# A change to a kernel

A Trainium2 kernel in raw Bass. Each change is traced through the code before it is run; then its result is given, and at the end why.

## The inputs

The reference program's inputs, by name, type and shape:

~~~text
x: float32 [32, 64, 128]
ctx_1024: float32 [32, 64, 128]
L0_xattn_Wq: float32 [128, 128]
L0_xattn_bq: float32 [128]
L0_xattn_Wk: float32 [128, 128]
L0_xattn_bk: float32 [128]
L0_xattn_Wv: float32 [128, 128]
L0_xattn_bv: float32 [128]
L0_xattn_Wo: float32 [128, 128]
L0_xattn_bo: float32 [128]
L0_ffn_w_gate: float32 [128, 8]
L0_ffn_w_g: float32 [8, 128, 176]
L0_ffn_w_u: float32 [8, 128, 176]
L0_ffn_w_d: float32 [8, 176, 128]
L1_xattn_Wq: float32 [128, 128]
L1_xattn_bq: float32 [128]
L1_xattn_Wk: float32 [128, 128]
L1_xattn_bk: float32 [128]
L1_xattn_Wv: float32 [128, 128]
L1_xattn_bv: float32 [128]
L1_xattn_Wo: float32 [128, 128]
L1_xattn_bo: float32 [128]
L1_ffn_gate_w: float32 [128, 8]
L1_ffn_W1: float32 [8, 128, 512]
L1_ffn_b1: float32 [8, 512]
L1_ffn_W2: float32 [8, 512, 128]
L1_ffn_b2: float32 [8, 128]
~~~

## The kernel

This version passes the check below. Parts that the changes do not touch are left out, as marked.

~~~python
import itertools
from contextlib import ExitStack
import numpy as np
import concourse.bass as bass
from concourse import mybir
F32 = mybir.dt.float32
F16 = mybir.dt.float16
BF16 = mybir.dt.bfloat16
U32 = mybir.dt.uint32
ALU = mybir.AluOpType
ACT = mybir.ActivationFunctionType
AX = mybir.AxisListType
P = 128
SEQ = 64
PER_TILE = P // SEQ
D = 128
HEADS = 16
HD = D // HEADS
# ... lines 19 to 23 left out
EXPERTS = 8
# ... lines 25 to 34 left out
WSCALE = 1024.0
ASCALE = 16.0
ROW = D + 4
SLOTS = 2048
ST = 256
MT = 23
LOADS = 4
OUTS = 8
# ... lines 43 to 49 stand in the diff
def build(nc, a, out):
    tokens = a["x"].shape[0] * a["x"].shape[1]
    TILES = tokens // P
    GROUPS = TILES // G
    GT = G * P
    with ExitStack() as ctx:
# ... lines 56 to 71 left out
        iota8 = sb("iota8", [P, EXPERTS], F32)
# ... lines 73 to 91 left out
        b2_rows = sb("b2_rows", [P, EXPERTS, D], F16)
# ... lines 93 to 111 left out
        wg, wu, wd = (w0_flat[:, 2 * HID0 * n:2 * HID0 * (n + 1)].rearrange("p (i f) -> p i f", i=2) for n in range(3))
# ... lines 113 to 121 left out
        b2_raw = q_T[0:33, :, :].rearrange("p i n -> p (i n)").bitcast(F32)[:, 0:EXPERTS * D].rearrange("p (e d) -> p e d", e=EXPERTS)
        b2_hi = q_T[0:33, 1, 0:EXPERTS * D].rearrange("p (e d) -> p e d", e=EXPERTS)
# ... lines 124 to 146 left out
        m_T = carve([2, P], BF16)
# ... lines 148 to 156 left out
        act_f = carve([4, GT], F32)
        gated = carve([4, GT], F32)
        hid = carve([4, 2, GT], F16)
        combT = carve([tokens], F16)
        fx = carve([GROUPS, G * P], F32)
        xTa = carve([2, tokens], F16)
# ... lines 163 to 166 left out
        top_i = carve([TILES, 8], F32).bitcast(U32)
        top_f = carve([TILES, 2], F32)
        diff = carve([TILES], F32)
        prob = carve([TILES, 2], F32)
        one_hot = carve([2, TILES, EXPERTS], F32)
        comb = carve([TILES, EXPERTS], F32)
        comb_words = used[0]
        comb16 = carve([TILES, P], F16)
# ... lines 175 to 180 left out
        place = carve([TILES, 2], F32).bitcast(U32)
# ... lines 182 to 195 left out
                                            fx[:, 2:4, :].rearrange("p g (m h d) -> p (g m) h d", m=2, h=2)) for n in range(4)]
        ps = ctx.enter_context(nc.psum_tensor("ps", [P, 8, 512], F32))
        half_bank = [ps[:, b, :].bitcast(F16) for b in range(8)]
# ... lines 199 to 205 stand in the diff
        A = sems("s_half s_ps mx mh ml mt_ps mt fold ex p_ps p_hi p_f p_lo p_lop o_ps rd on ot_ps ot y_ps res", "_a")
        F = [sems("xh xt_ps xt_hi lg_ps lg top idx ex pr up act hi lo down "
                  + ("xd xt_lo oh cb c16 ct_ps ct_a ct_d res t1 gt", "a16 rk_ps rk bs place tbl b1_ps b1 slots_ps xs_hi xs_lo gate y "
                     "tok nm wq sc ld0 ld1 ld2 ld3 so0 so1 so2 so3 so4 so5 so6 so7 sum0 sum1 sum2 sum3 add")[l], f"_f{l}") for l in range(2)]
        LD = [F[1][f"ld{n}"] for n in range(LOADS)]
        SO = [F[1][f"so{n}"] for n in range(OUTS)]
        SUM = [F[1][f"sum{n}"] for n in range(GROUPS)]
        sorted_rows = nc.dram_tensor("sorted_rows", (EXPERTS * SLOTS + ST, ROW), U32).ap()
        expert_sums = nc.dram_tensor("expert_sums", (2 * SLOTS + MT * ST, D), F32).ap()
        w_in = [a["L0_ffn_w_g"].rearrange("e d m -> d e m"), a["L0_ffn_w_u"].rearrange("e d m -> d e m"),
                a["L0_ffn_w_d"].rearrange("e m d -> (e m) d").rearrange("(j p) d -> p j d", p=P)]
        w_out = [wg, wu, wd]
# ... lines 218 to 227 left out
        def alive(t):
            return not isinstance(t, int) or 0 <= t < TILES
        def part_chosen(t):
            return next((p for p, (t0, t1) in enumerate(SORT_PARTS) if t == t1 + 2), None)
# ... lines 232 to 324 left out
        def _(act):
# ... lines 326 to 328 left out
            def weights_high(l):
                act.wait_ge(s["wt_ps"], l + 1)
                nc.scalar.activation(wq32[:, l, :], ps[:, 6, 0:P], ACT.Copy, scale=ASCALE).then_inc(s["wt_hi"], 1)
                nc.scalar.activation(wo32[:, l, :], ps[:, 6, 3 * P:4 * P], ACT.Copy, scale=ASCALE).then_inc(s["wt_hi"], 1)
                nc.scalar.activation(wT[:, 0, 4 * l + 1:4 * l + 4, :], ps[:, 6, P:4 * P].rearrange("p (a b) -> p a b", a=3),
                                     ACT.Copy, scale=ASCALE).then_inc(s["wt_hi"], 1)
# ... lines 335 to 339 left out
            def values_high(l, j):
                act.wait_ge(KV["v_ps"], 2 * GROUPS * l + j + 1)
                for h2 in range(2):
                    hi, lo, f = value_parts(j, h2)
                    nc.scalar.activation(hi, f, ACT.Copy).then_inc(KV["v_hi"], 1)
            def turned_queries(l, g):
# ... lines 346 to 348 left out
                nc.scalar.activation(xT32[:, g % 2, :], ps[:, 6, :], ACT.Copy).then_inc(KV["xt"], 1)
# ... lines 350 to 354 left out
            def split_high(n):
                c, r = n // 2, slice(n % 2 * HID0 // 2, (n % 2 + 1) * HID0 // 2)
                act.wait_ge(s["ch0_in"], 16 * 3)
                nc.scalar.activation(w_out[c][:, 0, r], w_stage0[c][:, r], ACT.Copy, scale=WSCALE).then_inc(s["ch_hi"], 1)
            def attention(l):
                q = A
                def step(t):
                    T = TILES * l + t
                    if l == 1 and t == -3:
                        values_high(1, 6)
                        values_high(1, 7)
                    if alive(t + 1):
                        act.wait_ge(q["p_ps"], 2 * T + 3)
# ... lines 368 to 381 stand in the diff
                        nc.scalar.activation(oT[:, (t - 1) % 2, :], ps[:, 7, 0:P], ACT.Copy).then_inc(q["ot"], 1)
                    if l == 1 and alive(t - 3):
                        turned_rows(t - 3)
                    if alive(t + 2):
                        for h in range(2):
                            act.wait_ge(q["fold"], 2 * T + 5 + h)
                            positive_wait(act, q["p_ps"], 2 * T + 1 + h)
                            nc.scalar.activation(probs[:, t % 2, h * HALF:(h + 1) * HALF], ps[:, 2 * (t % 2) + h, :], ACT.Exp,
                                                 scale=float(HD) ** -0.5 / ASCALE ** 2).then_inc(q["ex"], 1)
                    if alive(t + 1):
                        positive_wait(act, q["p_lop"], T)
                        nc.scalar.activation(p_f[:, (t + 1) % 2, :], ps[:, 5, :], ACT.Copy).then_inc(q["p_f"], 1)
                    if l == 1 and alive(t - 2):
# ... lines 395 to 404 left out
            def rows_normalise(j):
                act.wait_ge(F[1]["nm"], j + 1)
                nc.scalar.activation(rows32[:, j, 0:D], x[:, j, :], ACT.Identity, bias=shift[:, j:j + 1], scale=rstd[:, j:j + 1]).then_inc(F[1]["xh"], 1)
            def turned_rows(j):
# ... lines 409 to 411 left out
                nc.scalar.activation(xT_now[:, j % 2, :], ps[:, 6, 3 * P:4 * P], ACT.Copy).then_inc(q["xt_hi"], 1)
            def routing_high(q, p):
                t0, t1 = PARTS[p]
                act.wait_ge(q["xt_ps"], p + 1)
                nc.scalar.activation(xTa[:, 0, t0 * P:t1 * P], ps[:, part_bank[p], 0:(t1 - t0) * P], ACT.Copy).then_inc(q["xt_hi"], 1)
            def sort_rows():
                q = F[1]
                for t in range(TILES + 1, TILES + 4):
                    if alive(t - 2):
                        rows_normalise(t - 2)
                    if alive(t - 3):
                        turned_rows(t - 3)
# ... lines 424 to 431 stand in the diff
                nc.scalar.activation(prob[:, :, 1], diff, ACT.Exp).then_inc(q["ex"], 1)
                nc.scalar.activation(act_warm[:, l:l + 1], minus_half[:, :], ACT.Silu)
                act.wait_ge(q["ct_ps"], 2)
                nc.scalar.activation(combT[:, tokens // 2:tokens], half_bank[7], ACT.Copy).then_inc(q["ct_a"], 1)
            def experts0():
                q = F[0]
                for n in range(N0 + 1):
                    if n < N0:
                        act.wait_ge(q["up"], n + 1)
                        positive_wait(act, q["gt"], n - 3)
                        nc.scalar.activation(act_f[:, n % 4, :], ps[:, n % 2, :], ACT.Silu, scale=1 / WSCALE).then_inc(q["act"], 1)
                    if n >= 1:
                        act.wait_ge(q["gt"], n)
                        positive_wait(act, q["down"], n - 4)
                        nc.scalar.activation(hid[:, (n - 1) % 4, 0, :], gated[:, (n - 1) % 4, :], ACT.Copy).then_inc(q["hi"], 1)
                    if n % K0 in CHUNK_STEPS:
                        c = 4 * (n // K0) + CHUNK_STEPS.index(n % K0)
                        act.wait_ge((s["ch_in0"], s["ch_in1"])[c % 2], 16 * (c // 2 + 1))
                        nc.scalar.activation(w12[:, 0, c, :], w_stage[:, c % 2, :], ACT.Copy, scale=WSCALE).then_inc(s["ch_hi"], 1)
            def experts1():
                q = F[1]
                def slots_high(j):
                    act.wait_ge(q["slots_ps"], j + 1)
                    positive_wait(act, q["up"], 2 * j - 2)
                    nc.scalar.activation(xs_T[:, j % 2, 0, :], ps[:, 4 + j % 2, 0:ST], ACT.Copy).then_inc(q["xs_hi"], 1)
                def weigh(j):
                    act.wait_ge(q["down"], j + 1)
                    positive_wait(act, SO[j % OUTS], 32 * (j // OUTS))
                    nc.scalar.activation(ys[j % OUTS], ps[:, 6 + j % 2, 0:ST].rearrange("p (h d) -> p h d", h=2), ACT.Copy,
                                         scale=1 / WSCALE).then_inc(q["y"], 1)
                act.wait_ge(q["b1_ps"], 1)
                nc.scalar.activation(b1_now[:, :, :], ps[:, 3, 0:STEPS1 * MT].rearrange("p (f j) -> p f j", f=STEPS1), ACT.Copy).then_inc(q["b1"], 1)
                slots_high(0)
                slots_high(1)
                act.wait_ge(q["b1"], 1)
                for j in range(MT):
                    for u in range(2):
                        n = 2 * j + u
                        act.wait_ge(q["up"], n + 1)
                        positive_wait(act, q["lo"], n - 3)
                        for f in range(2):
                            nc.scalar.activation(act_f[:, n % 4, f * ST:(f + 1) * ST], ps[:, n % 4, f * ST:(f + 1) * ST], ACT.Gelu,
                                                 bias=b1_now[:, 2 * u + f, j:j + 1], scale=1 / WSCALE).then_inc(q["act"], 1)
# ... lines 475 to 486 left out
                for g in range(GROUPS):
                    act.wait_ge(SUM[g], 32)
                    for t in range(G * g, G * g + G):
                        nc.scalar.activation(sums[:, 1, t, :], sums[:, 1, t, :], ACT.Copy, scale=prob[:, t, 1:2]).then_inc(q["wq"], 1)
            weights_high(0)
            act.wait_ge(s["col_ps"], 1)
            nc.scalar.activation(cols[:, :], ps[:, 5, 0:P], ACT.Copy)
            nc.scalar.activation(bias16[:, :], ps[:, 5, N_B1:N_B1 + 6], ACT.Copy, scale=ASCALE).then_inc(s["cols"], 1)
            act.wait_ge(s["cols"], 1)
            act.wait_ge(s["zero"], 3)
            def context_high(g):
                act.wait_ge(s["ct_ps"], g + 1)
                nc.scalar.activation(ctx_T[:, 0, g * GT:(g + 1) * GT], ps[:, g % 2, :], ACT.Copy).then_inc(s["ct_hi"], 1)
# ... lines 500 to 530 left out
        def _(pool):
# ... lines 532 to 538 left out
            def rstds(t, width, n, slot=0):
# ... lines 540 to 543 left out
                nc.gpsimd.tensor_tensor(rstd[:, bass.ds(t, width)], mv[:, bass.ds(t, width), 1:2].rearrange("p a o -> p (a o)"),
                                        minus_half[:, 0:1].broadcast_to([P, width]), ALU.pow).then_inc(s["rs"], width)
            def row_normalise(l, t):
                pool.wait_ge(s["rs"], 2 * l * TILES + G * (t // G + 1))
                nc.gpsimd.tensor_scalar(fx[:, row_slot(l, t // G), (t % G) * P:(t % G + 1) * P], x[:, t, :], mv[:, t, 0:1], rstd[:, t:t + 1],
                                        ALU.subtract, ALU.mult).then_inc(KV["xh"], 1)
# ... lines 550 to 553 left out
            def attention(l):
                q = A
                def step(t):
                    T = TILES * l + t
                    if l == 1 and alive(t - 2):
                        j = t - 2
                        pool.wait_ge(s["ag"], j + 3 * TILES + 1)
                        nc.gpsimd.tensor_tensor(rstd[:, j:j + 1], mv[:, j, 1:2], minus_half[:, 0:1], ALU.pow).then_inc(s["rs"], 1)
                    if l == 0 and alive(t - 2):
                        j = t - 2
                        rstds(j, 1, j + TILES, j % 2)
                        if j < POOL_ROWS:
                            pool.wait_ge(s["rs"], j + (2 * l + 1) * TILES + 1)
                            nc.gpsimd.tensor_scalar(rows_now[j // G][:, j % G * P:(j % G + 1) * P], x[:, j, :], mv[:, j, 0:1], rstd[:, j:j + 1],
                                                    ALU.subtract, ALU.mult).then_inc(F[l]["xh"], 1)
                    if alive(t + 3):
                        v = (t + 3) % 2
                        pool.wait_ge(q["mx"], 2 * T + 8)
                        positive_wait(pool, q["mt_ps"], T + 2)
# ... lines 573 to 577 left out
                    if alive(t + 1):
# ... lines 579 to 588 left out
            def scatter(t):
                q = F[1]
                if t == 0:
                    pool.wait_ge(q["tok"], 1)
                pool.wait_ge(q["place"], next(p for p, (t0, t1) in enumerate(SORT_PARTS) if t0 <= t < t1) + 1)
                pool.wait_ge(q["xh"], t + 1)
                for c in range(2):
# ... lines 596 to 606 stand in the diff
            pool.wait_ge(s["zero"], 4)
            pool.wait_ge(s["ones"], 2)
            for g in range(GROUPS):
# ... lines 610 to 618 stand in the diff
                                        ALU.subtract).then_inc(q["lo"], 1)
                g, k = divmod(n - 6, STEPS0)
                if g >= 1 and k == 0:
                    rstds(G * (g - 1), G, G * (g - 1) + 2 * TILES)
# ... lines 623 to 627 left out
            pool.wait_ge(s["init"], 16 * (5 + FILLS + 1))
# ... lines 629 to 633 left out
            for j in range(MT):
                pool.wait_ge(q["gate"], j + 1)
# ... lines 636 to 640 left out
        def _(dve):
# ... lines 642 to 654 left out
            def weights_low(l):
                dve.wait_ge(s["wt_hi"], 3 * l + 3)
                nc.vector.scalar_tensor_tensor(wT[:, 1, 4 * l + 1:4 * l + 4, :].rearrange("p a b -> p (a b)"), ps[:, 6, P:4 * P], ASCALE,
                                               wT[:, 0, 4 * l + 1:4 * l + 4, :].rearrange("p a b -> p (a b)"),
                                               ALU.mult, ALU.subtract).then_inc(s["wt_lo"], 1)
            def value_bias_columns():
                for l in range(2):
                    nc.vector.tensor_copy(bv_cols[:, l, 0, 0:64:32], bias16[:, 3 * l + 2:3 * l + 3].broadcast_to([P, 2])).then_inc(s["bv"], 1)
                dve.wait_ge(s["bv"], 2)
                for l in range(2):
                    nc.vector.tensor_tensor(bv_cols[:, l, 1, 0:64:32], bias16[:, 3 * l + 2:3 * l + 3].broadcast_to([P, 2]), bv_cols[:, l, 0, 0:64:32],
# ... lines 666 to 713 left out
            def attention(l):
# ... lines 715 to 717 left out
                def statistics(t):
                    dve.wait_ge(q["res"], TILES * l + t + 1)
# ... lines 720 to 729 left out
                def row_shift(t):
                    dve.wait_ge(s["rs"], t + 3 * TILES + 1)
                    nc.vector.scalar_tensor_tensor(shift[:, t:t + 1], mv_now[:, t % 2, 0:1], -1.0, rstd[:, t:t + 1],
                                                   ALU.mult, ALU.mult).then_inc(F[1]["nm"], 1)
                def step(t):
# ... lines 735 to 743 left out
                    if alive(t - 1):
# ... lines 745 to 749 left out
                        for b in range(PER_TILE):
                            rows = slice(64 * b, 64 * b + 64)
                            nc.vector.tensor_tensor(
                                o_n[rows, u, :].rearrange("p (a h v) -> p a h v", h=2, v=HD), o[rows, :, b, :, 0:HD],
                                rden[rows, u, :].rearrange("p (a h o) -> p a h o", h=2, o=1).broadcast_to([64, PAIRS, 2, HD]),
                                ALU.mult).then_inc(q["on"], 1)
# ... lines 756 to 759 left out
                    if alive(t + 1):
                        dve.wait_ge(q["p_hi"], 2 * T + 3)
                        positive_wait(dve, q["o_ps"], T)
                        nc.vector.tensor_tensor(pT[:, (t + 1) % 2, 1, 0:4, :].rearrange("p a b -> p (a b)"), ps[:, 4, :],
                                                pT[:, (t + 1) % 2, 0, 0:4, :].rearrange("p a b -> p (a b)"), ALU.subtract).then_inc(q["p_lo"], 1)
                    if alive(t - 2):
# ... lines 766 to 774 stand in the diff
                        rank(F[l], 0)
                    if l == 0 and t == TILES:
                        rank(F[l], 2)
                    if alive(t + 3):
# ... lines 779 to 784 left out
                    if alive(t - 1):
                        dve.wait_ge(q["y_ps"], T)
                        nc.vector.scalar_tensor_tensor(x[:, t - 1, :], ps[:, 7, P:2 * P], inv, x[:, t - 1, :], ALU.mult, ALU.add).then_inc(q["res"], 1)
                    if l == 1 and alive(t - 2):
# ... lines 789 to 808 left out
            def choose(i):
                q = F[1]
                t0, t1 = SORT_PARTS[i]
                r, n = slice(t0, t1), t1 - t0
                c = 320 + EXPERTS * (t0 % 4)
                dve.wait_ge(q["lg_ps"], t1)
                nc.vector.tensor_copy(logits[:, r, :], ps[:, 7, c:c + n * EXPERTS].rearrange("p (t e) -> p t e", e=EXPERTS)).then_inc(q["lg"], 1)
                dve.wait_ge(q["lg"], i + 1)
                for t in range(t0, t1):
                    nc.vector.max(top_v[:, t, :], logits[:, t, :]).then_inc(q["top"], 1)
                for t in range(t0, t1):
                    dve.wait_ge(q["top"], t + 1)
                    nc.vector.max_index(top_i[:, t, :], top_v[:, t, :], logits[:, t, :]).then_inc(q["idx"], 1)
                dve.wait_ge(q["idx"], t1)
                nc.vector.tensor_copy(rows32[:, r, D:D + 2], top_i[:, r, 0:2]).then_inc(q["rk"], 1)
                dve.wait_ge(q["rk"], next(rank_steps))
                nc.vector.tensor_tensor(pick[:, r, :, :], iota8[:, :].unsqueeze(1).unsqueeze(1).broadcast_to([P, n, 2, EXPERTS]),
                                        rows32[:, r, D:D + 2].unsqueeze(3).broadcast_to([P, n, 2, EXPERTS]), ALU.is_equal).then_inc(q["rk"], 1)
                dve.wait_ge(q["rk"], next(rank_steps))
                nc.vector.tensor_tensor(chosen16[:, r, :], pick[:, r, 0, :], pick[:, r, 1, :], ALU.add).then_inc(q["a16"], 1)
            def locate(i):
                q = F[1]
                t0, t1 = SORT_PARTS[i]
# ... lines 832 to 836 left out
                nc.vector.tensor_tensor(bases[:, (i + 1) % 2, :], ps[:, 7, 384:392], base, ALU.add).then_inc(q["bs"], 1)
# ... lines 838 to 840 left out
                dve.wait_ge(q["rk"], next(rank_steps))
                with nc.allow_low_precision(reason="row numbers, whole and below 2 ** 15"):
                    nc.vector.tensor_reduce(place[:, r, :], picked[:, 0:n, :, :], axis=AX.X, op=ALU.add).then_inc(q["place"], 1)
                dve.wait_ge(q["place"], i + 1)
                dve.wait_ge(q["bs"], i + 1)
            def sort_rows():
# ... lines 847 to 857 left out
                nc.vector.tensor_tensor(prob[:, :, 1], prob[:, :, 1], prob[:, :, 0], ALU.mult).then_inc(q["pr"], 1)
            def tile_table(q):
                over_e = lambda ap: ap.unsqueeze(1).broadcast_to([P, MT, EXPERTS])
                over_t = lambda ap: ap.unsqueeze(2).broadcast_to([P, MT, EXPERTS])
                nc.vector.tensor_tensor(counts, bases[:, len(SORT_PARTS) % 2, :], first_row, ALU.subtract).then_inc(q["rk"], 1)
                dve.wait_ge(q["rk"], next(rank_steps))
                nc.vector.tensor_tensor(spans, counts.unsqueeze(2).broadcast_to([P, EXPERTS, 8]),
                                        multiples.unsqueeze(1).broadcast_to([P, EXPERTS, 8]), ALU.is_gt).then_inc(q["rk"], 1)
                dve.wait_ge(q["rk"], next(rank_steps))
                nc.vector.tensor_reduce(tiles_of, spans, axis=AX.X, op=ALU.add).then_inc(q["rk"], 1)
                dve.wait_ge(q["rk"], next(rank_steps))
                nc.vector.tensor_tensor(spans, upto, tiles_of.unsqueeze(1).broadcast_to([P, EXPERTS, EXPERTS]), ALU.mult).then_inc(q["rk"], 1)
                dve.wait_ge(q["rk"], next(rank_steps))
                nc.vector.tensor_reduce(ends, spans, axis=AX.X, op=ALU.add).then_inc(q["rk"], 1)
                dve.wait_ge(q["rk"], next(rank_steps))
                nc.vector.tensor_tensor(passed, over_t(tile_id), over_e(ends), ALU.is_ge).then_inc(q["rk"], 1)
                dve.wait_ge(q["rk"], next(rank_steps))
                nc.vector.tensor_reduce(tile_e, passed, axis=AX.X, op=ALU.add).then_inc(q["rk"], 1)
                dve.wait_ge(q["rk"], next(rank_steps))
                nc.vector.tensor_scalar(expert_i, tile_e, EXPERTS - 1.0, None, ALU.min).then_inc(q["tbl"], 1)
                nc.vector.tensor_tensor(weighed, passed, over_e(tiles_of), ALU.mult).then_inc(q["rk"], 1)
                dve.wait_ge(q["rk"], next(rank_steps))
                nc.vector.tensor_reduce(tile_n, weighed, axis=AX.X, op=ALU.add).then_inc(q["rk"], 1)
                dve.wait_ge(q["rk"], next(rank_steps))
                nc.vector.scalar_tensor_tensor(tile_n, tile_n, -float(ST), tile_first, ALU.mult, ALU.add).then_inc(q["rk"], 1)
                dve.wait_ge(q["rk"], next(rank_steps))
                nc.vector.scalar_tensor_tensor(tile_row, tile_e, float(SLOTS), tile_n, ALU.mult, ALU.add).then_inc(q["rk"], 1)
                dve.wait_ge(q["rk"], next(rank_steps))
                nc.vector.tensor_scalar(row_i, tile_row, float(EXPERTS * SLOTS), None, ALU.min).then_inc(q["tbl"], 1)
                nc.vector.tensor_scalar(own_e, tile_e, EXPERTS - 1.0, lane, ALU.min, ALU.is_equal).then_inc(q["tbl"], 1)
            def chunk0_low(n):
                c, r = n // 2, slice(n % 2 * HID0 // 2, (n % 2 + 1) * HID0 // 2)
                dve.wait_ge(s["ch_hi"], n + 1)
                nc.vector.scalar_tensor_tensor(w_out[c][:, 1, r], w_stage0[c][:, r], WSCALE, w_out[c][:, 0, r],
# ... lines 892 to 898 stand in the diff
                rank(q, 3)
# ... lines 900 to 912 stand in the diff
                nc.vector.reciprocal(prob[:, :, 0], diff).then_inc(q["pr"], 1)
                dve.wait_ge(q["pr"], 3)
                nc.vector.tensor_tensor(prob[:, :, 1], prob[:, :, 1], prob[:, :, 0], ALU.mult).then_inc(q["pr"], 1)
                dve.wait_ge(q["pr"], 4)
                dve.wait_ge(q["oh"], 2)
                for c in range(2):
                    nc.vector.tensor_tensor(one_hot[:, c, :, :], one_hot[:, c, :, :],
                                            prob[:, :, c:c + 1].broadcast_to([P, TILES, EXPERTS]), ALU.mult).then_inc(q["oh"], 1)
# ... lines 921 to 929 stand in the diff
                nc.vector.tensor_copy(combT[:, 0:tokens // 2], half_bank[6]).then_inc(q["ct_d"], 1)
            def normalise(l, t):
                dve.wait_ge(s["rs"], t + (1 + (2 * l + 1) * TILES))
                nc.vector.tensor_scalar(rows_now[t // G][:, t % G * P:(t % G + 1) * P], x[:, t, :], mv[:, t, 0:1], rstd[:, t:t + 1],
                                        ALU.subtract, ALU.mult).then_inc(F[l]["xd"], 1)
            def rank(q, p):
                t0, t1 = PARTS[p]
                dve.wait_ge(q["lg_ps"], p + 1)
                nc.vector.tensor_scalar(logits[:, t0:t1, :], ps[:, part_bank[p], 0:(t1 - t0) * EXPERTS].rearrange("p (t e) -> p t e", e=EXPERTS),
                                        1 / WSCALE, None, ALU.mult).then_inc(q["lg"], 1)
                dve.wait_ge(q["lg"], p + 1)
                for t in range(t0, t1):
                    nc.vector.max(top_v[:, t, :], logits[:, t, :]).then_inc(q["top"], 1)
                for t in range(t0, t1):
                    dve.wait_ge(q["top"], t + 1)
                    nc.vector.max_index(top_i[:, t, :], top_v[:, t, :], logits[:, t, :]).then_inc(q["idx"], 1)
            def low(q, p):
                t0, t1 = PARTS[p]
                dve.wait_ge(q["xt_hi"], p + 1)
                nc.vector.tensor_tensor(xTa[:, 1, t0 * P:t1 * P], ps[:, part_bank[p], 0:(t1 - t0) * P], xTa[:, 0, t0 * P:t1 * P],
                                        ALU.subtract).then_inc(q["xt_lo"], 1)
            def experts0():
                q = F[0]
                nc.vector.memset(wait_carrier[:, :], 0.0).then_inc(q["res"], 1)
                for n in range(N0):
                    dve.wait_ge(q["act"], n + 1)
                    nc.vector.scalar_tensor_tensor(act_f[:, n % 4, :], ps[:, 2 + n % 2, :], 1 / WSCALE, act_f[:, n % 4, :],
                                                   ALU.mult, ALU.mult).then_inc(q["t1"], 1)
                    dve.wait_ge(q["t1"], n + 1)
                    positive_wait(dve, q["lo"], n - 3)
                    nc.vector.tensor_tensor(gated[:, n % 4, :], ps[:, 4 + n % 2, :], act_f[:, n % 4, :], ALU.mult).then_inc(q["gt"], 1)
                    for h in range(2):
                        if (n - h) % K0 in CHUNK_STEPS:
                            c = 4 * ((n - h) // K0) + CHUNK_STEPS.index((n - h) % K0)
                            dve.wait_ge(s["ch_hi"], PIECES + c + 1)
                            r = slice(h * M1, (h + 1) * M1)
                            nc.vector.scalar_tensor_tensor(w12[:, 1, c, r], w_stage[:, c % 2, r], WSCALE, w12[:, 0, c, r],
                                                           ALU.mult, ALU.subtract).then_inc(s["ch_lo"], 1)
                    if n > STEPS0 and (n - 4) % STEPS0 == 0:
                        residual0(n // STEPS0 - 1)
            def residual0(g):
                q = F[0]
                dve.wait_ge(q["down"], STEPS0 * (g + 1))
                nc.vector.scalar_tensor_tensor(
                    x[:, G * g:G * g + G, :].rearrange("p t d -> p (t d)"), ps[:, 6 + g % 2, :], 1 / WSCALE,
                    x[:, G * g:G * g + G, :].rearrange("p t d -> p (t d)"), ALU.mult, ALU.add).then_inc(q["res"], 1)
                n = 2 * TILES + G * g
                dve.wait_ge(q["res"], g + 2)
# ... lines 978 to 984 left out
            def experts1():
                q = F[1]
                def arrive(j):
                    m = j % LOADS
                    dve.wait_ge(q["xs_hi"], j + 1)
                    nc.vector.tensor_tensor(xs_T[:, j % 2, 1, :], ps[:, 4 + j % 2, 0:ST], xs_T[:, j % 2, 0, :], ALU.subtract).then_inc(q["xs_lo"], 1)
                    dve.wait_ge(LD[m], 16 * (j // LOADS + 1))
                    nc.vector.tensor_scalar(own[:, j % 2, :], slots32[:, m, :, D], tile_e[:, j:j + 1], -float(SLOTS), ALU.is_equal, ALU.mult).then_inc(q["rk"], 1)
                    dve.wait_ge(q["rk"], next(rank_steps))
                    nc.vector.tensor_tensor(to_now[:, j % 2, :], own[:, j % 2, :], slots32[:, m, :, D + 2], ALU.add).then_inc(q["rk"], 1)
                    dve.wait_ge(q["rk"], next(rank_steps))
                    nc.vector.tensor_tensor(to_row[:, j, :], to_now[:, j % 2, :], spare_row[:, j, :], ALU.min).then_inc(q["gate"], 1)
                dve.wait_ge(q["tbl"], 3)
                arrive(0)
                arrive(1)
                for j in range(MT):
                    for u in range(2):
# ... lines 1002 to 1004 left out
                        nc.vector.tensor_copy(hid1[:, n % 8, 0, :], act_f[:, n % 4, :]).then_inc(q["hi"], 1)
                        dve.wait_ge(q["hi"], n + 1)
                        nc.vector.tensor_tensor(hid1[:, n % 8, 1, :], act_f[:, n % 4, :], hid1[:, n % 8, 0, :], ALU.subtract).then_inc(q["lo"], 1)
# ... lines 1008 to 1013 left out
                        nc.vector.scalar_tensor_tensor(x[:, t, :], sums[:, 0, t, :], prob[:, t, 0:1], x[:, t, :], ALU.mult, ALU.add).then_inc(q["add"], 1)
# ... lines 1015 to 1018 left out
                        nc.vector.tensor_tensor(x[:, t0:t0 + 2, :], x[:, t0:t0 + 2, :], sums[:, 1, t0:t0 + 2, :], ALU.add).then_inc(q["add"], 1)
# ... lines 1020 to 1060 left out
        def _(pe):
            def three(dst, lhs, rhs, start=True, stop=True, **kw):
                pe.matmul(dst, lhs[0], rhs[0], start=start, stop=False, **kw)
                pe.matmul(dst, lhs[0], rhs[1], start=False, stop=False, **kw)
                return pe.matmul(dst, lhs[1], rhs[0], start=False, stop=stop, **kw)
# ... lines 1066 to 1225 left out
            def sort_step(t):
                q = F[1]
                i = part_ranked(t)
                if i is not None:
                    pe.wait_ge(q["a16"], i + 1)
                    t0, t1 = SORT_PARTS[i]
# ... lines 1232 to 1236 left out
                    for j in range(t0, t1):
                        mm = pe.matmul(ps[:, 7, 384:392], every16[:, :], chosen16[:, j, :], start=(j == t0), stop=(j == t1 - 1))
                    mm.then_inc(q["rk_ps"], 1)
                if alive(t - 3):
# ... lines 1241 to 1244 left out
            def sort_rows():
                for t in range(TILES + 1, TILES + 4):
                    bank7_read(t)
                    if alive(t - 3):
# ... lines 1249 to 1251 left out
            def turn_part(l, p):
                q = F[l]
                t0, t1 = PARTS[p]
# ... lines 1255 to 1260 left out
                for t in range(t0, t1):
                    if t < POOL_ROWS:
                        pe.wait_ge(q["xh"], t + 1)
                    else:
                        pe.wait_ge(q["xd"], t - POOL_ROWS + 1)
                    mm = pe.transpose(ps[:, part_bank[p], (t - t0) * P:(t - t0 + 1) * P], rows_now[t // G][:, t % G * P:(t % G + 1) * P], ident[:, :])
                mm.then_inc(q["xt_ps"], 1)
            def part_logits(l, p):
                q = F[l]
                t0, t1 = PARTS[p]
                pe.wait_ge(s["small_lo"], 1)
                pe.wait_ge(q["xt_lo"], p + 1)
                for t in range(t0, t1):
                    r = slice(t * P, (t + 1) * P)
                    mm = three(ps[:, part_bank[p], (t - t0) * EXPERTS:(t - t0 + 1) * EXPERTS], (xTa[:, 0, r], xTa[:, 1, r]),
                               (gate_w[:, l, 0, :], gate_w[:, l, 1, :]))
                mm.then_inc(q["lg_ps"], 1)
            def routing(l):
                q = F[l]
                turn_part(l, 3)
                turn_part(l, 4)
                part_logits(l, 3)
                part_logits(l, 4)
                pe.wait_ge(q["lg"], 4)
# ... lines 1285 to 1291 stand in the diff
                    if t % 8 == 7:
                        mm.then_inc(q["ct_ps"], 1)
            def down(dst, h, w, first, last):
                for t in range(G):
                    r = slice(t * P, (t + 1) * P)
                    mm = three(dst[:, r], (h[:, 0, r], h[:, 1, r]), w, start=first and t == 0, stop=last, skip_group_check=True)
# ... lines 1298 to 1301 left out
                tok = slice(1024 * i + GT * (k // STEPS0), 1024 * i + GT * (k // STEPS0) + GT)
                return i, k, f, tok
            def gate_up(n):
                i, k, f, tok = place0(n)
                xs = (xTa[:, 0, tok], xTa[:, 1, tok])
                positive_wait(pe, F[0]["gt"], n - 1)
                three(ps[:, k % 2, :], (wg[:, 0, f], wg[:, 1, f]), xs)
                three(ps[:, 2 + k % 2, :], (wu[:, 0, f], wu[:, 1, f]), xs)
            def experts0():
                q = F[0]
                pe.wait_ge(q["ct_d"], 1)
                for n in range(N0 + LAG0):
                    if n < N0:
                        _, k, f, tok = place0(n)
                        if n >= 2:
                            gate_up(n)
                        if n == K0:
                            pe.wait_ge(q["ct_a"], 1)
                        positive_wait(pe, q["gt"], n - 1)
                        pe.matmul(ps[:, 4 + k % 2, :], expert_rows[:, f], combT[:, tok], start=True, stop=True).then_inc(q["up"], 1)
                    elif n > N0:
                        project_keys(1, n - N0 - 1)
                    if n >= LAG0:
# ... lines 1325 to 1327 left out
                        if f == 0 and g >= 2:
                            pe.wait_ge(q["res"], g)
                        down(ps[:, 6 + g % 2, :], hid[:, j % 4, :, :],
                             (wd[:, 0, f * P:(f + 1) * P], wd[:, 1, f * P:(f + 1) * P]), f == 0, f == STEPS0 - 1).then_inc(q["down"], 1)
            def experts1():
                q = F[1]
                def turn(j):
                    pe.wait_ge(LD[j % LOADS], 16 * (j // LOADS + 1))
                    positive_wait(pe, q["xs_lo"], j - 1)
                    for h in range(2):
                        mm = pe.transpose(ps[:, 4 + j % 2, h * P:(h + 1) * P], slots32[:, j % LOADS, h, 0:D], ident[:, :])
                    mm.then_inc(q["slots_ps"], 1)
                def up(j, e):
                    pe.wait_ge(q["xs_lo"], j + 1)
                    for u in range(2):
                        n = 2 * j + u
                        positive_wait(pe, q["act"], 2 * (n - 3))
                        for f2 in range(2):
                            f = 2 * u + f2
                            fs = slice(f * P, (f + 1) * P)
                            mm = three(ps[:, n % 4, f2 * ST:(f2 + 1) * ST], (w1[:, 0, e, fs], w1[:, 1, e, fs]),
                                       (xs_T[:, j % 2, 0, :], xs_T[:, j % 2, 1, :]))
                        mm.then_inc(q["up"], 1)
                def down(j, e):
                    positive_wait(pe, q["y"], j - 1)
                    dst = [ps[:, 6 + j % 2, h * P:(h + 1) * P] for h in range(2)]
                    for h in range(2):
                        pe.matmul(dst[h], two_rows[:, :], b2_rows[:, e, :], start=(h == 0), stop=False, skip_group_check=True)
                    for f in range(STEPS1):
# ... lines 1357 to 1360 left out
                        for h in range(2):
                            r = slice((2 * (f % 2) + h) * P, (2 * (f % 2) + h + 1) * P)
                            mm = three(dst[h], (hid1[:, n % 8, 0, r], hid1[:, n % 8, 1, r]), w,
# ... lines 1364 to 1455 left out
~~~

## The check

Each version is built for the chip and then run in the instruction-level simulator with its race detector on. The run must end, and the outputs must be finite and agree with the reference within bounds. A version can fail by a data race, a semaphore race, a deadlock, NaN or inf, wrong values, a read of memory that it has not written, or a refusal by the build. The simulator fills memory that was never written with NaN and refuses most reads of bytes that still belong to an earlier tile. The race detector takes semaphore waits and drains, with what follows from them, as order. Queue order serves between TensorE's matmuls and transposes, except in the row-tile case below; on another engine it does not order a compute instruction's write after an earlier compute instruction's read, whatever the distance. It also counts as data races, when nothing orders them, two engines on one PSUM bank and 32-partition quadrant, reads included; two matmuls from different row tiles of one tiling mode into one bank and quadrant; and two Pool instructions in which different Q7 cores both read or both write the same 16 partitions, the cores being counted from each operand's start partition. A wait on an engine's compute instruction covers its earlier compute instructions. Most reads of SBUF or PSUM bytes last written under another tensor's name are refused, padding included.

## Change 1, to the kernel above

~~~diff
--- before.py
+++ after.py
@@ -43,7 +43,7 @@
 FILLS = 16
 SORT_PARTS = ((0, 4), (4, 8), (8, 10), (10, 12), (12, 14), (14, 15), (15, 16))
 TABLE = 192
-HI_ROW, LO_ROW, HI2_ROW = 0, 32, 64
+HI_ROW, LO_ROW = 0, 32
 def positive_wait(eng, sem, value):
     if not isinstance(value, int) or value > 0:
         eng.wait_ge(sem, value)
@@ -199,7 +199,7 @@
         m_bank = ps[:, 7, 2 * P:2 * P + P // 2].bitcast(BF16)
         PARTS = ((0, 4), (4, 8), (8, 12), (12, 15), (15, 16))
         part_bank = (0, 1, 2, 3, 5)
-        POOL_ROWS = 12
+        POOL_ROWS = 15
         s = sems("ld_x0 ld_x1 ld_x2 ld_x3 ld_c0 ld_c1 ld_c2 ld_c3 ld_w0 ld_w1 ld_k ld_s col_ps cols ids ones wt_ps wt_hi wt_lo ct_ps ct_hi ct_lo "
                  "small_hi small_lo zero st agg ag rs out_d ch0_in ch_in0 ch_in1 ch_hi ch_lo init bv bo_ps bo b2")
         KV = sems("k_ps k_hi k_lo v_ps v_hi v_lo kd0 kd1 xh xt_ps xt q_ps q_hi q_lo", "_kv")
@@ -368,14 +368,14 @@
                         positive_wait(act, q["o_ps"], T)
                         nc.scalar.activation(pT[:, (t + 1) % 2, 0, 0:4, :], ps[:, 4, :].rearrange("p (a b) -> p a b", a=4),
                                              ACT.Copy).then_inc(q["p_hi"], 1)
+                    if alive(t + 2):
+                        act.wait_ge(q["mt_ps"], T + 3)
+                        positive_wait(act, q["fold"], 2 * T + 2)
+                        nc.scalar.activation(m_T[:, t % 2, :], m_bank, ACT.Copy).then_inc(q["mt"], 1)
                     if alive(t + 1):
                         act.wait_ge(q["p_ps"], 2 * T + 4)
                         nc.scalar.activation(pT[:, (t + 1) % 2, 0, 4:8, :], ps[:, 5, :].rearrange("p (a b) -> p a b", a=4),
                                              ACT.Copy).then_inc(q["p_hi"], 1)
-                    if alive(t + 2):
-                        act.wait_ge(q["mt_ps"], T + 3)
-                        positive_wait(act, q["fold"], 2 * T + 2)
-                        nc.scalar.activation(m_T[:, t % 2, :], m_bank, ACT.Copy).then_inc(q["mt"], 1)
                     if alive(t - 1):
                         act.wait_ge(q["ot_ps"], T)
                         positive_wait(act, q["y_ps"], T - 2)
@@ -424,8 +424,15 @@
                 act.wait_ge(q["pr"], 1)
                 nc.scalar.activation(prob[:, :, 1], diff, ACT.Exp).then_inc(q["ex"], 1)
                 nc.scalar.activation(act_warm[:, 1:2], minus_half[:, :], ACT.Gelu)
+            def output_bias_rows():
+                act.wait_ge(s["b2"], 32)
+                nc.scalar.activation(b2_rows[0:1, :, :], b2_raw[0:1, :, :], ACT.Copy, scale=WSCALE)
+                nc.scalar.activation(b2_hi[32:33, :, :], b2_raw[32:33, :, :], ACT.Copy, scale=WSCALE).then_inc(s["b2"], 1)
+                act.wait_ge(s["b2"], 33)
+                nc.scalar.activation(b2_raw[32:33, :, :], b2_raw[32:33, :, :], ACT.Copy, scale=WSCALE).then_inc(s["b2"], 1)
             def routing(l):
                 q = F[l]
+                output_bias_rows()
                 routing_high(q, 3)
                 routing_high(q, 4)
                 act.wait_ge(q["pr"], 1)
@@ -596,11 +603,6 @@
                     nc.gpsimd.indirect_dma_start(out=sorted_rows, out_offset=bass.IndirectOffsetOnAxis(ap=place[:, t, c:c + 1], axis=0),
                                                  in_=rows32[:, t, :].bitcast(U32), in_offset=None).then_inc(q["sc"], 16)
             def output_bias_rows():
-                pool.wait_ge(s["b2"], 32)
-                nc.gpsimd.tensor_scalar(b2_rows[0:1, :, :], b2_raw[0:1, :, :], WSCALE, None, ALU.mult)
-                nc.gpsimd.tensor_scalar(b2_hi[32:33, :, :], b2_raw[32:33, :, :], WSCALE, None, ALU.mult).then_inc(s["b2"], 1)
-                pool.wait_ge(s["b2"], 33)
-                nc.gpsimd.tensor_scalar(b2_raw[32:33, :, :], b2_raw[32:33, :, :], WSCALE, None, ALU.mult).then_inc(s["b2"], 1)
                 pool.wait_ge(s["b2"], 34)
                 nc.gpsimd.tensor_tensor(b2_rows[32:33, :, :], b2_raw[32:33, :, :], b2_hi[32:33, :, :], ALU.subtract).then_inc(s["b2"], 1)
                 pool.wait_ge(s["b2"], 35)
@@ -610,9 +612,15 @@
                 rstds(G * g, G, G * g, g % 2 * G)
                 queries_normalise(g)
             attention(0)
-            pool.wait_ge(s["rs"], 2 * TILES)
+            q = F[0]
+            pool.wait_ge(q["idx"], TILES)
+            nc.gpsimd.tensor_copy(top_f, top_i[:, :, 0:2]).then_inc(q["idx"], 1)
+            pool.wait_ge(q["idx"], TILES + 1)
+            pool.wait_ge(s["init"], 80)
+            for c in range(2):
+                nc.gpsimd.tensor_tensor(one_hot[:, c, :, :], iota8[:, :].unsqueeze(1).broadcast_to([P, TILES, EXPERTS]),
+                                        top_f[:, :, c:c + 1].broadcast_to([P, TILES, EXPERTS]), ALU.is_equal).then_inc(q["oh"], 1)
             output_bias_rows()
-            q = F[0]
             for n in range(N0):
                 pool.wait_ge(q["hi"], n + 1)
                 nc.gpsimd.tensor_tensor(hid[:, n % 4, 1, :], gated[:, n % 4, :], hid[:, n % 4, 0, :],
@@ -766,9 +774,6 @@
                         statistics(t - 2)
                     if l == 0 and t == TILES - 2:
                         low(F[l], 0)
-                    if l == 0 and t == TILES:
-                        normalise(l, TILES - 4)
-                        normalise(l, TILES - 3)
                     if l == 0 and t == TILES - 2:
                         low(F[l], 1)
                     if l == 0 and t == TILES - 1:
@@ -892,7 +897,6 @@
                                                ALU.mult, ALU.subtract).then_inc(s["ch_lo"], 1)
             def routing(l):
                 q = F[l]
-                normalise(l, TILES - 2)
                 normalise(l, TILES - 1)
                 low(q, 3)
                 low(q, 4)
@@ -900,13 +904,6 @@
                 rank(q, 4)
                 dve.wait_ge(q["top"], TILES)
                 nc.vector.tensor_tensor(diff, top_v[:, :, 1], top_v[:, :, 0], ALU.subtract).then_inc(q["pr"], 1)
-                dve.wait_ge(q["idx"], TILES)
-                nc.vector.tensor_copy(top_f, top_i[:, :, 0:2]).then_inc(q["idx"], 1)
-                dve.wait_ge(q["idx"], TILES + 1)
-                dve.wait_ge(s["init"], 80)
-                for c in range(2):
-                    nc.vector.tensor_tensor(one_hot[:, c, :, :], iota8[:, :].unsqueeze(1).broadcast_to([P, TILES, EXPERTS]),
-                                            top_f[:, :, c:c + 1].broadcast_to([P, TILES, EXPERTS]), ALU.is_equal).then_inc(q["oh"], 1)
                 dve.wait_ge(q["ex"], 1)
                 nc.vector.tensor_scalar(diff, prob[:, :, 1], 1.0, None, ALU.add).then_inc(q["pr"], 1)
                 dve.wait_ge(q["pr"], 2)
@@ -921,9 +918,8 @@
                 dve.wait_ge(q["oh"], 4)
                 nc.vector.tensor_tensor(comb, one_hot[:, 0, :, :], one_hot[:, 1, :, :], ALU.add).then_inc(q["cb"], 1)
                 dve.wait_ge(q["cb"], 1)
-                for col in (HI_ROW, HI2_ROW):
-                    nc.vector.tensor_copy(comb16[:, :, col:col + EXPERTS], comb).then_inc(q["c16"], 1)
-                dve.wait_ge(q["c16"], 2)
+                nc.vector.tensor_copy(comb16[:, :, HI_ROW:HI_ROW + EXPERTS], comb).then_inc(q["c16"], 1)
+                dve.wait_ge(q["c16"], 1)
                 nc.vector.tensor_tensor(comb16[:, :, LO_ROW:LO_ROW + EXPERTS], comb, comb16[:, :, HI_ROW:HI_ROW + EXPERTS],
                                         ALU.subtract).then_inc(q["c16"], 1)
                 dve.wait_ge(q["ct_ps"], 1)
@@ -1285,7 +1281,7 @@
                 pe.wait_ge(s["ch_lo"], PIECES)
                 gate_up(0)
                 gate_up(1)
-                pe.wait_ge(q["c16"], 3)
+                pe.wait_ge(q["c16"], 2)
                 for t in range(TILES):
                     c = (t % 8) * P
                     mm = pe.transpose(half_bank[6 + t // 8][:, c:c + P], comb16[:, t, :], ident16[:, :])
~~~

### Trace

1. The hunks, in order.
   - Constants: `HI2_ROW` (64) goes.
   - `POOL_ROWS` goes from 12 to 15: tiles 12 to 14 of `rows_now` move to Pool, touching `xh` and `xd`.
   - ACT `step`: the `m_T` copy from `m_bank` (bank 7, `mt_ps`, `fold`, `mt`) moves ahead of the second `pT` copy (bank 5, `p_ps`, `p_hi`).
   - ACT `routing`: gains `output_bias_rows`, with three scaled copies over `b2_raw`, `b2_rows`, `b2_hi` and semaphore `b2`.
   - Pool `output_bias_rows`: loses those three operations.
   - Pool after `attention(0)`: loses `pool.wait_ge(s["rs"], 2 * TILES)` and gains `top_f`, `one_hot`, with `idx`, `init`, `oh`.
   - DVE: loses `normalise` for 12, 13 and 14, and loses `top_f` and `one_hot`. `c16` is counted once fewer.
   - PE: waits `c16` 2 in place of 3.

2. Row split, TILES = 16, G = 4. Pool's step t has j = t-2 and normalises while `j < POOL_ROWS`. Trips: j=0 at t=2, waiting `rs` 17; j=12 at t=14, waiting `rs` 29; j=14 at t=16, waiting `rs` 31. At j=15 only `rstds` runs. `xh` therefore ends at 15. `turn_part` for part (12,15) waits `xh` 13, 14, 15. Part (15,16) waits `xd` `15 - 15 + 1` = 1, and the one remaining `normalise(l, TILES - 1)` gives 1. The counts agree. What `rows_now[3]` overlays is on left-out lines, so its earlier readers cannot be checked.

3. Does `c16` still add up? DVE increments once for HI, waits 1, then increments once for LO, making 2. PE waits 2. The columns of `comb16` at 64 to 71 are no longer written here, and PE transposes all 128 columns. Whether they are zeroed and what `expert_rows` holds in those rows is left out. The columns between HI and LO are already read without a printed write, so a general fill of `comb16` is likely (`comb_words` marks its start). The value of rows 64 to 71 stays open.

4. Could the moved `m_T` copy close a cycle? ACT now needs `mt_ps` T+3 before it makes `p_hi` 2T+4. This hangs if PE's transpose for tile t+2 sits behind a wait for that `p_hi`. PE's attention lines are left out, so no cycle can be shown. The copy keeps its own waits `mt_ps` T+3 and `fold` 2T+2.

5. ACT `output_bias_rows`. It waits `b2` 32 (the loads), writes `b2_rows[0:1]`, then `b2_hi[32:33]` with an increment to 33. It waits 33, which covers both reads of the raw rows, then scales `b2_raw[32:33]` in place, giving 34. Pool waits 34, subtracts, giving 35, and waits 35. Every increment is separated by a wait. The operands are SBUF, one partition each, starting at 0 or 32, legal on ScalarE. No order is missing between ACT and Pool.

6. `idx` and `oh`. DVE's 16 `max_index` operations bring `idx` to 16. Pool waits 16, copies `top_f`, and waits 17. Pool's two comparisons bring `oh` to 2. DVE waits `oh` 2 before its multiplies, which bring it to 4. The `init` wait of 80 moves to Pool. DVE gets it through `oh`, because Pool's comparisons come after it. These operands are SBUF on Pool with start partition 0 and 128 partitions, so each core stays in its own 16 partitions.

7. What did the removed Pool wait order? In `attention(0)` the last Pool instruction is at t=17: j=15 runs `rstds(15, 1, 31, 1)`, whose increment brings `rs` to 32. `pool.wait_ge(s["rs"], 2 * TILES)` waits 32, so it covered every earlier Pool instruction before `output_bias_rows` began. That function works on partition 32 alone, with its operands starting at 32. The new code's `idx` 17 wait covers everything up to and including `top_f`, so `rstds` and the rows are ordered. The two `one_hot` comparisons come after that wait.

8. Is anything waited between those comparisons and the subtraction? The sequence on Pool is:
   - `tensor_tensor(one_hot[:, 0, ...]).then_inc(q["oh"], 1)`
   - `tensor_tensor(one_hot[:, 1, ...]).then_inc(q["oh"], 1)`
   - `pool.wait_ge(s["b2"], 34)`
   - `tensor_tensor(b2_rows[32:33], b2_raw[32:33], b2_hi[32:33], ALU.subtract)`

   There is no `pool.wait_ge(q["oh"], 2)`. Does `b2` 34 imply `oh` 2? The increments to 33 and 34 come from ACT's `output_bias_rows`, first in ACT's `routing`, ahead of `routing_high(q, 3)`. ACT waits there only on `b2`. The comparisons need `idx` 16, which needs part 4 ranked, which needs `routing_high(q, 4)`, which ACT issues after those b2 copies. So 34 is reached without any dependence on `oh`, and generally long before the comparisons start.

9. Do different cores meet? Cores are counted from each operand's start partition. A comparison starts at partition 0 over 128 partitions, so core 2 reads `iota8` and `top_f` and writes `one_hot` on partitions 32 to 47. The subtraction starts at 32 with one partition, so core 0 reads and writes partition 32, in the same 16 partitions. Both read there and both write there, by different cores. The Trainium skill (GPSIMD Engine Reference) states that consecutive Pool instructions are no barrier between the Q7 cores, and that a completion semaphore wait is what orders them. None stands here. The buffers differ, but the check counts the 16 partitions.

10. Is the pair ordered later, or by another path? `pool.wait_ge(s["b2"], 35)` comes after the subtraction, so it cannot help. DVE's use of `oh` orders DVE, not Pool. The comparison at c=1 and the subtraction are adjacent with nothing between them but the already satisfied `b2` wait, on every schedule.

11. Weighing. The open points (columns 64 to 71, the overlay of `rows_now[3]`, PE's place for the `mt` transpose) rest on left-out lines. A hang from the `mt` move would come earlier if it existed, but nothing printed shows one. The printed lines do show an unordered pair of Pool instructions across cores 2 and 0 on partitions 32 to 47, where the removed `rs` wait used to drain Pool. The forecast is a data race reported at the bias subtraction against the `one_hot` comparisons.

Verdict before the run: it fails with a data race (chance of passing: 13 in 100).

### Result

The version was refused by the build.

~~~text
AssertionError: tensor_tensor on nc.gpsimd: is_equal with in0 dt.float32, in1 dt.float32 and out dt.float32 has no Pool-engine datapath: with a floating-point out the Pool engine runs only pow, or add, subtract and mult on floating-point inputs (neuron-cc: NCC_IBIR766 "the Pool engine only supports pow/add/subtract/mult for float TensorTensor", or NCC_IXCG966 / NCC_IXCG083 when in0 is a 32- or 64-bit integer); use nc.vector.tensor_tensor
  line 1449, in kernel: build(nc, args, out)
  line 537, in build: @block.gpsimd
  line 621, in _: nc.gpsimd.tensor_tensor(one_hot[:, c, :, :], iota8[:, :].unsqueeze(1).broadcast_to([P, TILES, EXPERTS]),
~~~

## Trying a fix

The build stops at line 621, the first `nc.gpsimd.tensor_tensor(one_hot[:, c, :, :], ...)`. `iota8`, `top_f` and `one_hot` are all F32 and the operation is `ALU.is_equal`. For a floating-point output the message allows Pool only pow, or add, subtract and mult on floating-point inputs. The change moved these comparisons from DVE to Pool. The other printed Pool `tensor_tensor` calls use pow or subtract, and the build accepted the `top_f` copy before line 621.

Both comparisons must return to DVE, after `idx` reaches 17 and `init` reaches 80. The `top_f` copy can stay on Pool. Its wait for `idx` 17 then stands directly before `output_bias_rows`, so the unordered Pool pair of steps 8 to 10 goes too. DVE again makes `oh` 2 before its multiplies.

~~~diff
--- before.py
+++ after.py
@@ -617,8 +617,4 @@
             nc.gpsimd.tensor_copy(top_f, top_i[:, :, 0:2]).then_inc(q["idx"], 1)
             pool.wait_ge(q["idx"], TILES + 1)
-            pool.wait_ge(s["init"], 80)
-            for c in range(2):
-                nc.gpsimd.tensor_tensor(one_hot[:, c, :, :], iota8[:, :].unsqueeze(1).broadcast_to([P, TILES, EXPERTS]),
-                                        top_f[:, :, c:c + 1].broadcast_to([P, TILES, EXPERTS]), ALU.is_equal).then_inc(q["oh"], 1)
             output_bias_rows()
             for n in range(N0):
@@ -905,4 +901,9 @@
                 dve.wait_ge(q["top"], TILES)
                 nc.vector.tensor_tensor(diff, top_v[:, :, 1], top_v[:, :, 0], ALU.subtract).then_inc(q["pr"], 1)
+                dve.wait_ge(q["idx"], TILES + 1)
+                dve.wait_ge(s["init"], 80)
+                for c in range(2):
+                    nc.vector.tensor_tensor(one_hot[:, c, :, :], iota8[:, :].unsqueeze(1).broadcast_to([P, TILES, EXPERTS]),
+                                            top_f[:, :, c:c + 1].broadcast_to([P, TILES, EXPERTS]), ALU.is_equal).then_inc(q["oh"], 1)
                 dve.wait_ge(q["ex"], 1)
                 nc.vector.tensor_scalar(diff, prob[:, :, 1], 1.0, None, ALU.add).then_inc(q["pr"], 1)
~~~

No comparison remains on Pool, and `oh` still reaches 2 and then 4. DVE supplies `idx` 16 before it waits for Pool's 17, so that exchange closes no cycle. Pool is drained before the bias subtraction. The refusal came before the simulator ran, so the overlay of `rows_now[3]`, rows 64 to 71, the earlier `m_T` copy and the bias copies on ACT remain untested. Their left-out lines are the main risk, but a pass is more likely. Chance of passing: 72 in 100.

The patched version passed the check.

The pass confirms that DVE can take the comparisons, with the `top_f` copy left on Pool; the patched version was not run on a chip. The patch cures the fault, since Pool is no longer asked for `is_equal`. It gives up the move of the two comparisons to Pool and keeps the other hunks. The copy could return to DVE too. No run tested the race of steps 8 to 10, nor any other hunk alone.

## Why change 1 failed

The deciding rule comes from the message: with a floating-point output, Pool's `tensor_tensor` has only a short list of operations, and a comparison is not on it. The build settles this while the instruction is being recorded, before any semaphore or race is examined. Before the change both comparisons stood in DVE's `routing` as `nc.vector.tensor_tensor`, the engine that the message names.

On a chip. The build refuses this version, so no program exists and nothing reaches a chip.

The trace in hindsight. Step 6 went wrong. It took the moved comparisons, checked their counts, memory and partitions ("These operands are SBUF on Pool with start partition 0 and 128 partitions"), and did not ask whether Pool has `ALU.is_equal` for float32. The operation and the `F32` carvings are printed. The printed Pool `tensor_tensor` calls of the original use only `ALU.pow` and `ALU.subtract`, and every printed `is_equal` there stands on DVE, which was a cue to question the move.

Steps 7 to 10 found a second fault by reading: two Pool comparisons and the subtraction on partition 32 with no wait on the comparisons between them. It was not tested, since the build stopped first. The patched version does not have this pair. Its Pool wait for `idx` 17 stands directly before `output_bias_rows()` and covers the earlier Pool instructions.

Step 3 called a general fill of `comb16` likely, which no printed line shows, and left rows 64 to 71 open. The pass shows that the outputs stay within bounds with a `c16` count of 2. It also shows no hang from the moved `m_T` copy of step 4. Step 11 ranked the race first without ruling out a refusal by the build.

To carry over. When a change moves an elementwise instruction to Pool, check the operation together with its input and output dtypes, not only memory and partitions: the builder refuses a float32 `tensor_tensor` with `is_equal` there. Settle this before studying races, since the refusal comes first.
